# A change to a kernel

A Trainium2 kernel in Tile. Each change is traced through the code before it is run; then its result is given, and at the end why.

## The reference

~~~python
import numpy as np
import jax
import jax.numpy as jnp
def _softmax(x, axis=-1):
    return jax.nn.softmax(x, axis=axis)
def _gelu(x):
    return jax.nn.gelu(x, approximate=True)
def _silu(x):
    return jax.nn.silu(x)
def _sigmoid(x):
    return jax.nn.sigmoid(x)
def _layernorm(x, axis=-1, eps=1e-05):
    m = jnp.mean(x, axis=axis, keepdims=True)
    v = jnp.var(x, axis=axis, keepdims=True)
    return (x - m) / jnp.sqrt(v + eps)
def _scatter_add(tgt, idx, src, axis=0):
    return tgt.at[idx].add(src)
def _segment_sum(src, seg, n):
    return jax.ops.segment_sum(src, seg, n)
kernel_name = 'mk_adaln_d1_jaxref_r4_bd6188'
def setup_inputs(seed: int=0):
    np.random.seed(seed)
    _w = jnp.asarray
    def _L0_attn_setup():
        import jax, jax.numpy as jnp
        import numpy as np
        D_MODEL = 256
        N_HEADS = 16
        SEQ_LEN = 512
        BATCH = 4
        D_HEAD = D_MODEL // N_HEADS
        key = jax.random.key(seed)
        ks = jax.random.split(key, 5)
        s = 1.0 / np.sqrt(D_MODEL)
        x = jax.random.normal(ks[0], (BATCH, SEQ_LEN, D_MODEL), dtype=jnp.float32)
        W_qkv = jax.random.uniform(ks[1], (3 * D_MODEL, D_MODEL), jnp.float32, -s, s)
        b_qkv = jax.random.uniform(ks[2], (3 * D_MODEL,), jnp.float32, -s, s)
        W_o = jax.random.uniform(ks[3], (D_MODEL, D_MODEL), jnp.float32, -s, s)
        b_o = jax.random.uniform(ks[4], (D_MODEL,), jnp.float32, -s, s)
        return {'x': x, 'W_qkv': W_qkv, 'b_qkv': b_qkv, 'W_o': W_o, 'b_o': b_o}
    _L0_attn_in = _L0_attn_setup()
    def _L0_ffn_setup():
        import jax, jax.numpy as jnp
        import numpy as np
        D_MODEL, D_FF, N_EXPERTS, TOP_K = (256, 512, 8, 2)
        B, S = (2, 512)
        key = jax.random.key(seed)
        k1, k2, k3, k4 = jax.random.split(key, 4)
        scale = 0.02
        return {'x': jax.random.normal(k1, (B, S, D_MODEL), dtype=jnp.float32), 'gate_w': jax.random.normal(k2, (D_MODEL, N_EXPERTS), dtype=jnp.float32) * scale, 'w1': jax.random.normal(k3, (N_EXPERTS, D_MODEL, D_FF), dtype=jnp.float32) * scale, 'w2': jax.random.normal(k4, (N_EXPERTS, D_FF, D_MODEL), dtype=jnp.float32) * scale}
    _L0_ffn_in = _L0_ffn_setup()
    _L0_c = _w((lambda *s: np.random.randn(*s).astype(np.float32) * 0.05)(4, 256))
    _L0_wmod = _w((lambda *s: np.random.randn(*s).astype(np.float32) * 0.05)(256, 6 * 256) * 256 ** (-0.5))
    _d = {'L0_attn_x': _L0_attn_in['x'], 'L0_attn_W_qkv': _L0_attn_in['W_qkv'], 'L0_attn_b_qkv': _L0_attn_in['b_qkv'], 'L0_attn_W_o': _L0_attn_in['W_o'], 'L0_attn_b_o': _L0_attn_in['b_o'], 'L0_ffn_gate_w': _L0_ffn_in['gate_w'], 'L0_ffn_w1': _L0_ffn_in['w1'], 'L0_ffn_w2': _L0_ffn_in['w2'], 'L0_c': _L0_c, 'L0_wmod': _L0_wmod}
    _x0 = _d['L0_attn_x']
    _d['L0_attn_x'] = jax.random.normal(jax.random.fold_in(jax.random.key(seed), 1), (4, 1024, 256), dtype=_x0.dtype)
    del _x0
    return _d
def reference(L0_attn_x, L0_attn_W_qkv, L0_attn_b_qkv, L0_attn_W_o, L0_attn_b_o, L0_ffn_gate_w, L0_ffn_w1, L0_ffn_w2, L0_c, L0_wmod):
    def _L0_attn_ref(x, W_qkv, b_qkv, W_o, b_o):
        import jax, jax.numpy as jnp
        import numpy as np
        D_MODEL = 256
        N_HEADS = 16
        SEQ_LEN = 512
        BATCH = 4
        D_HEAD = D_MODEL // N_HEADS
        b, t, d = x.shape
        qkv = x @ W_qkv.T + b_qkv
        qkv = qkv.reshape(b, t, 3, N_HEADS, D_HEAD)
        Q, K, V = jnp.moveaxis(qkv, 2, 0)
        Q = Q.transpose(0, 2, 1, 3)
        K = K.transpose(0, 2, 1, 3)
        V = V.transpose(0, 2, 1, 3)
        scores = jnp.einsum('bhqd,bhkd->bhqk', Q, K) / np.sqrt(D_HEAD)
        causal = jnp.triu(jnp.full((t, t), -jnp.inf, dtype=scores.dtype), k=1)
        attn = jax.nn.softmax(scores + causal, axis=-1)
        O = jnp.einsum('bhqk,bhkd->bhqd', attn, V)
        O = O.transpose(0, 2, 1, 3).reshape(b, t, d)
        return O @ W_o.T + b_o
    def _L0_ffn_ref(x, gate_w, w1, w2):
        import jax, jax.numpy as jnp
        import numpy as np
        D_MODEL, D_FF, N_EXPERTS, TOP_K = (256, 512, 8, 2)
        B, S = (2, 512)
        router_logits = jnp.einsum('bsd,de->bse', x, gate_w)
        top_logits, top_idx = jax.lax.top_k(router_logits, TOP_K)
        top_w = jax.nn.softmax(top_logits, axis=-1)
        combine = jnp.sum(jax.nn.one_hot(top_idx, N_EXPERTS, dtype=x.dtype) * top_w[..., None], axis=-2)
        h = jax.nn.silu(jnp.einsum('bsd,edf->ebsf', x, w1))
        y = jnp.einsum('ebsf,efd->ebsd', h, w2)
        out = jnp.einsum('ebsd,bse->bsd', y, combine)
        return out
    x = L0_attn_x
    mod = (_silu(L0_c) @ L0_wmod).reshape(L0_c.shape[0], 6, 1, -1)
    sa, ca, ga, sb, cb, gb = (mod[:, 0], mod[:, 1], mod[:, 2], mod[:, 3], mod[:, 4], mod[:, 5])
    ga = (2 * (ga >= 0) - 1) * jnp.maximum(jnp.abs(ga), 0.25)
    gb = (2 * (gb >= 0) - 1) * jnp.maximum(jnp.abs(gb), 0.25)
    h = _layernorm(x, axis=-1) * (1 + ca) + sa
    x = x + ga * _L0_attn_ref(h, L0_attn_W_qkv, L0_attn_b_qkv, L0_attn_W_o, L0_attn_b_o)
    h = _layernorm(x, axis=-1) * (1 + cb) + sb
    x = x + gb * _L0_ffn_ref(h, L0_ffn_gate_w, L0_ffn_w1, L0_ffn_w2)
    return x
_drawn_inputs = setup_inputs
def setup_inputs(seed=0):
    import zlib
    import numpy as np
    out = dict(_drawn_inputs(seed))
    spreads = {}
    factors = {'L0_attn_W_qkv': 7.467,
     'L0_attn_b_qkv': 8.0,
     'L0_attn_W_o': 5.903,
     'L0_attn_b_o': 21.513,
     'L0_ffn_gate_w': 4.912,
     'L0_ffn_w1': 4.274,
     'L0_ffn_w2': 4.233,
     'L0_c': 3.062,
     'L0_wmod': 3.011}
    for name, (base, spread) in spreads.items():
        noise = np.random.default_rng([zlib.crc32(name.encode()), seed]).standard_normal(out[name].shape)
        drawn = base * np.exp(spread * noise) if base else spread * noise
        out[name] = jnp.asarray(drawn.astype(out[name].dtype))
    for name, factor in factors.items():
        out[name] = (out[name] * factor).astype(out[name].dtype)
    return out
~~~

## The kernel

This version passes the check below. Parts that the changes do not touch are left out, as marked.

~~~python
from collections import deque
from contextlib import ExitStack
import concourse.bass as bass
import concourse.tile as tile
from concourse import mybir
from concourse.masks import make_identity
from concourse._compat import with_exitstack
F32 = mybir.dt.float32
I32 = mybir.dt.int32
BF16 = mybir.dt.bfloat16
AF = mybir.ActivationFunctionType
ALU = mybir.AluOpType
AX = mybir.AxisListType
PSUM = bass.MemoryType.PSUM
DRAM = bass.MemoryType.DRAM
P = 128
D = 256
NDC = D // P
H = 16
DH = D // H
HW = 32
NQD = H * HW // P
E = 8
FF = 512
NFC = FF // P
BLK = 256
RW = D + 3
EPS = 1e-5
MASKED = -(2.0**127)
SCALE = 1.0 / DH**0.5
def layer_norm_pieces(nc, pool, x_b, eps, tag):
    nt = x_b.shape[1]
    mv = pool.tile([P, nt, 2], F32, tag=f"mv{tag}", name=f"mv{tag}")
    rs = pool.tile([P, nt], F32, tag=f"rs{tag}", name=f"rs{tag}")
    def stats(t):
        st = pool.tile([P, 6], F32, tag=f"st{tag}", name=f"st{tag}")
        nc.vector.bn_stats(st, x_b[:, t, :])
        nc.vector.bn_aggr(mv[:, t, :], st)
    def inverse():
        ve = pool.tile([P, nt], F32, tag=f"ve{tag}", name=f"ve{tag}")
        nc.vector.tensor_scalar(ve, mv[:, :, 1], EPS, None, ALU.add)
        nc.scalar.activation(rs, mv[:, :, 1], AF.Sqrt, bias=eps)
        nc.vector.reciprocal(rs, rs)
        nw = pool.tile([P, nt], F32, tag=f"nw{tag}", name=f"nw{tag}")
        nc.vector.tensor_tensor(nw, rs, rs, ALU.mult)
        nc.vector.tensor_tensor(nw, nw, ve, ALU.mult)
        nc.vector.tensor_scalar(nw, nw, -0.5, 1.5, ALU.mult, ALU.add)
        nc.vector.tensor_tensor(rs, rs, nw, ALU.mult)
    return (mv, rs), [lambda t=t: stats(t) for t in range(nt)] + [inverse]
def normalized(nc, pool, x_b, mv, rs, half, tag):
    xn = pool.tile([P, 4, D], F32, tag=f"xn{tag}", name=f"xn{tag}")
    for i in range(4):
        t = 4 * half + i
        nc.vector.tensor_scalar(
            xn[:, i, :], x_b[:, t, :], mv[:, t, 0:1], rs[:, t : t + 1], ALU.subtract, ALU.mult
        )
    return xn
def transposed(nc, ps, xn, dc, ident, out, scale, bias):
    for i in range(4):
        nc.tensor.transpose(ps[:, i * P : (i + 1) * P], xn[:, i, dc * P : (dc + 1) * P], ident)
    nc.scalar.activation(out, ps, AF.Identity, bias=bias, scale=scale)
# ... lines 62 to 79 left out
):
    nc = tc.nc
    B, T, _ = x.shape
    NT = T // P
    NH = T // 512
    NTOK = B * T
    NB = (2 * NTOK - E) // BLK + E
    EARLY = -(-(2 * (NTOK - T) - E * (BLK - 1)) // BLK)
    ROWS = NTOK + BLK
    JUNK = E * ROWS
    const = ctx.enter_context(tc.tile_pool(name="const", bufs=1))
    xpool = ctx.enter_context(tc.tile_pool(name="xpool", bufs=1))
    dram = ctx.enter_context(tc.tile_pool(name="dram", bufs=1, space=DRAM))
    slots = dram.tile([JUNK + BLK, RW], F32, name="slots")
    blank = dram.tile([BLK, RW], F32, name="blank")
    mods = dram.tile([B, 4, D], F32, name="mods")
    def ctile(shape, name, dtype=F32):
        return const.tile(shape, dtype, tag=name, name=name)
    xs = [xpool.tile([P, NT, D], F32, tag=f"x{b}", name=f"x{b}") for b in range(B)]
# ... lines 99 to 128 left out
    before, ones = ctile([P, P], "before"), ctile([P, P], "ones")
# ... lines 130 to 135 left out
    def counted(pattern, name, base=0, channel=0):
        shape = [P, *(n for _, n in pattern)]
        i = ctile(shape, name + "_i", I32)
        nc.gpsimd.iota(i, pattern=pattern, base=base, channel_multiplier=channel)
        f = ctile(shape, name)
        nc.gpsimd.tensor_copy(f, i)
        return i, f
# ... lines 143 to 160 left out
    with tc.tile_pool(name="setup", bufs=1) as sp, tc.tile_pool(name="setup2", bufs=2) as sp2, tc.tile_pool(
        name="setup_ps", bufs=2, space=PSUM
    ) as sps:
        sc = sp.tile([P, NDC, B], F32, name="sc")
        nc.scalar.dma_start(out=sc, in_=cT.rearrange("(c p) b -> p c b", p=P))
        wm = sp.tile([P, NDC, 6 * D], F32, name="wm")
        nc.scalar.dma_start(out=wm, in_=wmod.rearrange("(c p) n -> p c n", p=P))
        for w, w_s in ((wq, wq_s), (wk, wk_s)):
            padded = sp2.tile([P, NDC, H, HW], F32, name="padded")
# ... lines 170 to 172 left out
        ps_m = sps.tile([P, 4, B], F32, name="ps_m")
# ... lines 174 to 181 left out
        rest = sp.tile([B, 4, D], F32, name="rest")
        for n in range(2):
            ps_g = sps.tile([B, 512], F32, name="ps_g")
# ... lines 185 to 190 left out
        rows = sp.tile([B, 4, D], F32, name="rows")
        g = rest[:, 0:4:3, :]
        sg = sp.tile([B, 2, D], F32, name="sg")
        nc.gpsimd.tensor_scalar(sg, g, 0.0, 2.0, ALU.is_ge, ALU.mult)
        nc.vector.scalar_tensor_tensor(g, g, -1.0, g, ALU.mult, ALU.max)
        nc.vector.tensor_scalar(g, g, 0.25, None, ALU.max)
        nc.vector.scalar_tensor_tensor(rows[:, 0:2, :], sg, -1.0, g, ALU.add, ALU.mult)
        nc.gpsimd.tensor_scalar(rows[:, 2, :], rest[:, 2, :], 1.0, None, ALU.add)
        nc.gpsimd.tensor_copy(rows[:, 3, :], rest[:, 1, :])
        nc.scalar.dma_start(out=mods, in_=rows)
    with tc.tile_pool(name="fill", bufs=1) as fp:
        fill = fp.tile([P, BLK // P, RW], F32, name="fill")
# ... lines 203 to 206 left out
        for rows in (blank, slots[JUNK : JUNK + BLK, :]):
            nc.scalar.dma_start(out=rows.rearrange("(p j) d -> p j d", p=P), in_=fill)
    rp = ctx.enter_context(tc.tile_pool(name="rp", bufs=1))
    route = {}
    def tmp(name, shape, dtype=F32):
        return rp.tile(shape, dtype, tag=name, name=name)
    def apart(inst, group, others, reason):
        for o in others:
            tc.declare_no_dep(inst, group=o, reason=reason)
        tc.add_to_no_dep_group(group, inst)
    def in_order(inst):
        tc.keep_in_program_order(inst)
    def route_pieces(b, misc):
        def begin():
            route["md"] = tmp("md", [P, 2, D])
            for k in range(2):
                nc.sync.dma_start(out=route["md"][:, k, :], in_=mods[b, 2 + k, :].partition_broadcast(P))
            route["hr"] = tmp("hr", [P, NT, RW])
            route["lg"] = tmp("lg", [P, NT, E])
            route["ln"], route["ln_pieces"] = layer_norm_pieces(nc, rp, xs[b], eps, "b")
        def ln(*ks):
            for k in ks:
                route["ln_pieces"][k]()
        def row(t):
            mv, rs = route["ln"]
            r = route["hr"][:, t, 0:D]
            in_order(nc.vector.scalar_tensor_tensor(
                r, xs[b][:, t, :], mv[:, t, 0:1], route["md"][:, 0, :], ALU.subtract, ALU.mult
            ))
            nc.vector.scalar_tensor_tensor(r, r, rs[:, t : t + 1], route["md"][:, 1, :], ALU.mult, ALU.add)
        def turned(half, dc):
            if dc == 0:
                route["h2T"] = tmp("h2T", [P, NDC, 512])
            ps = misc()
            for i in range(4):
                nc.tensor.transpose(
                    ps[:, i * P : (i + 1) * P], route["hr"][:, 4 * half + i, dc * P : (dc + 1) * P], ident
                )
            nc.scalar.copy(route["h2T"][:, dc, :], ps)
        def logits(half):
            ps = misc()
            for i in range(4):
                for dc in range(NDC):
                    nc.tensor.matmul(
                        ps[:, i * E : (i + 1) * E], route["h2T"][:, dc, i * P : (i + 1) * P], gw[:, dc, :],
                        start=(dc == 0), stop=(dc == NDC - 1),
                    )
            nc.vector.tensor_copy(
                route["lg"][:, 4 * half : 4 * half + 4, :],
                ps[:, 0 : 4 * E].rearrange("p (i e) -> p i e", e=E),
            )
        def compare():
            lg = route["lg"]
            other = lg.unsqueeze(2).to_broadcast([P, NT, E, E])
            own = lg.unsqueeze(3).to_broadcast([P, NT, E, E])
            route["gt"], route["eq"] = tmp("gt", [P, NT, E, E]), tmp("eq", [P, NT, E, E])
            in_order(nc.vector.tensor_tensor(route["gt"], other, own, ALU.is_gt))
            nc.vector.tensor_tensor(route["eq"], other, own, ALU.is_equal)
        def count():
            gt, eq = route["gt"], route["eq"]
            in_order(nc.vector.tensor_tensor(eq, eq, lower.unsqueeze(1).to_broadcast([P, NT, E, E]), ALU.mult))
            nc.vector.tensor_tensor(gt, gt, eq, ALU.add)
        def ranks():
            route["rank"] = tmp("rank", [P, NT, E])
            in_order(nc.vector.tensor_reduce(route["rank"], route["gt"], AX.X, ALU.add))
            route["sels"], route["tops"] = [None] * 2, [None] * 2
            select(0)
        def select(k):
            route["sels"][k] = s = tmp(f"sel{k}", [P, NT, E])
            in_order(nc.vector.tensor_scalar(s, route["rank"], float(k), None, ALU.is_equal))
            pr = tmp("pr", [P, NT, E])
            nc.vector.tensor_tensor(pr, s, route["lg"], ALU.mult)
            route["tops"][k] = top = tmp(f"top{k}", [P, NT])
            nc.vector.tensor_reduce(top, pr, AX.X, ALU.add)
        def second():
            select(1)
            tops = route["tops"]
            route["ex"] = ex = tmp("ex", [P, NT])
            nc.vector.tensor_tensor(ex, tops[1], tops[0], ALU.subtract)
            nc.scalar.activation(ex, ex, AF.Exp)
        def shares():
            ex, wa = route["ex"], tmp("wa", [P, NT])
            in_order(nc.vector.tensor_scalar(wa, ex, 1.0, None, ALU.add))
            nc.vector.reciprocal(top_w[:, b, 0, :], wa)
            nc.vector.tensor_tensor(top_w[:, b, 1, :], top_w[:, b, 0, :], ex, ALU.mult)
            route["both"] = tmp("both", [P, NT, E])
            nc.vector.tensor_tensor(route["both"], route["sels"][0], route["sels"][1], ALU.add)
        def sums():
            if b > 0:
                in_order(nc.vector.tensor_copy(cumt[:, 0, :], cumt[:, NT, :]))
            for t in range(NT):
                nc.vector.tensor_tensor(cumt[:, t + 1, :], cumt[:, t, :], route["both"][:, t, :], ALU.add)
        def place():
            sels, both = route["sels"], route["both"]
            ps = misc()[:, 0 : NT * E]
# ... lines 302 to 311 left out
            route["slot"], route["sloti"] = slot, tmp("sloti", [P, 2, NT], I32)
        def send(k, t):
            hr, at = route["hr"], route["sloti"][:, k, t : t + 1]
            if t == 0:
                if k == 0:
                    in_order(nc.gpsimd.tensor_copy(hr[:, :, D].bitcast(I32), token[:, b, :]))
                    in_order(nc.gpsimd.tensor_copy(hr[:, :, D + 2], batch[:, b, :]))
                in_order(nc.gpsimd.tensor_copy(hr[:, :, D + 1], top_w[:, b, k, :]))
            in_order(nc.scalar.copy(at, route["slot"][:, k, t : t + 1]))
            sent = nc.gpsimd.indirect_dma_start(
                out=slots, out_offset=bass.IndirectOffsetOnAxis(ap=at, axis=0), in_=hr[:, t, :], in_offset=None,
            ).ins
            reason = "no two tokens have the same slot, and none has a slot of an earlier full block or a blank"
            if b < B - 1:
                apart(sent, "sent", ("sent",), reason)
            else:
                apart(sent, "last", ("sent", "last", "early", "blanks"), reason)
        work = [
            (begin,), (ln, 0, 1), (ln, 2, 3), (ln, 4, 5), (ln, 6, 7), (ln, NT),
            (row, 0), (row, 1), (row, 2), (row, 3), (row, 4, turned, 0, 0), (row, 5, turned, 0, 1),
            (row, 6, logits, 0), (row, 7), (turned, 1, 0), (turned, 1, 1), (logits, 1), (compare,),
            (count,), (ranks,), (second,), (shares,), (sums,), (place,),
        ]
        return [piece_of(w) for w in work], [lambda k=k, t=t: send(k, t) for k in range(2) for t in range(NT)]
    def piece_of(words):
        calls = []
        for w in words:
            if callable(w):
                calls.append((w, []))
            else:
                calls[-1][1].append(w)
        return lambda: [f(*a) for f, a in calls]
    def counts(misc):
        ps = misc()[:, 0:E]
        nc.tensor.matmul(ps, ones, cumt[:, NT, :], start=True, stop=True)
        count = tmp("count", [P, E])
        nc.vector.tensor_copy(count, ps)
        return count
    def n_blocks(count, least, name):
        n = NTOK // BLK
        first = tmp("first_n", [P, n])
        nc.vector.tensor_scalar(first, steps, float(least), None, ALU.add)
        more = tmp("more", [P, E, n])
        nc.vector.tensor_tensor(
            more, count.unsqueeze(2).to_broadcast([P, E, n]), first.unsqueeze(1).to_broadcast([P, E, n]), ALU.is_ge
        )
        nb = tmp(name, [P, E])
        nc.vector.tensor_reduce(nb, more, AX.X, ALU.add)
        return nb
    def ends_of(nb):
        ends = tmp("ends", [P, E, E])
        nc.vector.tensor_tensor(ends, nb.unsqueeze(1).to_broadcast([P, E, E]), upto, ALU.mult)
        end = tmp("end", [P, E])
        nc.vector.tensor_reduce(end, ends, AX.X, ALU.add)
        return end
    def fill_table(table, nb, end, skip):
# ... lines 368 to 377 left out
        nc.vector.tensor_tensor(width, width, nb, ALU.add)
        nc.vector.tensor_tensor(past, past, width.unsqueeze(1).to_broadcast([P, n, E]), ALU.mult)
        nc.vector.tensor_reduce(first, past, AX.X, ALU.add)
        nc.vector.scalar_tensor_tensor(first, blocks[:, 0:n], skip[:, 0:1], first, ALU.add, ALU.subtract)
        nc.vector.tensor_scalar(first, first, float(BLK), None, ALU.mult)
        nc.vector.tensor_scalar(live, expert, float(E), None, ALU.is_lt)
        nc.vector.tensor_tensor(first, first, live, ALU.mult)
        nc.vector.scalar_tensor_tensor(first, expert, float(ROWS), first, ALU.mult, ALU.add)
        nc.vector.tensor_scalar(expert, expert, float(E - 1), None, ALU.min)
        nc.vector.tensor_copy(table[:, 0, :], expert)
        nc.vector.tensor_copy(table[:, 1, :], first)
    def early_pieces(misc):
        def ends():
            route["full"] = n_blocks(counts(misc), BLK, "full")
            route["end"] = ends_of(route["full"])
        def table():
            nc.vector.memset(taken, 0.0)
            fill_table(tables[0], route["full"], route["end"], taken)
        def rest():
            ahead = tmp("ahead", [P, E])
            nc.vector.tensor_tensor(ahead, route["end"], route["full"], ALU.subtract)
            nc.vector.tensor_scalar(ahead, ahead, -1.0, float(EARLY), ALU.mult, ALU.add)
            nc.vector.tensor_scalar(ahead, ahead, 0.0, None, ALU.max)
            nc.vector.tensor_tensor(taken[:, 0:E], ahead, route["full"], ALU.min)
            nc.vector.tensor_copy(taken[:, E : E + 1], taken[:, E - 1 : E])
        return [ends, table, rest]
    def late_table(misc):
        route["count"] = count = counts(misc)
        at = tmp("blanks", [P, E])
        nc.vector.tensor_tensor(at, count, ebase, ALU.add)
        nc.vector.tensor_copy(blank_at, at)
        nb = n_blocks(count, 1, "part")
        nc.vector.tensor_tensor(nb, nb, taken[:, 0:E], ALU.subtract)
        fill_table(tables[1], nb, ends_of(nb), taken)
    def blanks(first):
        for e in (first, first + 1):
            r = nc.values_load(
                blank_at[0:1, e : e + 1], engines=[mybir.EngineType.SP], min_val=e * ROWS,
                max_val=e * ROWS + NTOK, skip_runtime_bounds_check_because="counts are made on the chip",
            )
            filled = nc.sync.dma_start(out=slots[bass.ds(r, BLK), :], in_=blank).ins
            apart(filled, "blanks", ("sent", "last", "early", "blanks"), "blanks lie behind the tokens")
    NJ = BLK // P
    gb = xs[0][:, 0:B, :]
    def number(i, k, top, engine):
        table, at = (tables[0], i) if i < EARLY else (tables[1], i - EARLY)
        return nc.values_load(
            table[0:1, k, at : at + 1], engines=[engine], min_val=0, max_val=top,
            skip_runtime_bounds_check_because="the table is made on the chip",
        )
    def fetch_rows(i, xb):
        r = number(i, 1, JUNK, mybir.EngineType.SP)
        got = nc.sync.dma_start(
            out=xb, in_=slots[bass.ds(r, BLK), :].rearrange("(p j) d -> p j d", j=NJ)
        ).ins
        if i < EARLY:
            apart(got, "early", ("last", "blanks"), "a full block has no later tokens and no blanks")
    def load_weights(i, wa, wb):
        e = number(i, 0, E - 1, mybir.EngineType.SP)
        nc.sync.dma_start(out=wa, in_=w1[bass.ds(e, 1)].rearrange("a (c p) f -> p (a c) f", p=P))
        nc.sync.dma_start(out=wb, in_=w2[bass.ds(e, 1)].rearrange("a (c p) d -> p (a c) d", p=P))
        return wa, wb
    def gates_of(xb, share, gs):
        nc.vector.tensor_tensor(
            share, batches, xb[:, :, D + 2 : D + 3].to_broadcast([P, NJ, B]), ALU.is_equal
        )
        nc.vector.tensor_tensor(share, share, xb[:, :, D + 1 : D + 2].to_broadcast([P, NJ, B]), ALU.mult)
        for j in range(NJ):
            nc.vector.tensor_scalar(gs[:, j, :], gb[:, 0, :], share[:, j, 0:1], None, ALU.mult)
            for b in range(1, B):
                nc.vector.scalar_tensor_tensor(
                    gs[:, j, :], gb[:, b, :], share[:, j, b : b + 1], gs[:, j, :], ALU.mult, ALU.add
                )
        return gs
    def turned(xb, ps, xt):
        for dc in range(NDC):
            for j in range(NJ):
                nc.tensor.transpose(ps[:, dc, j * P : (j + 1) * P], xb[:, j, dc * P : (dc + 1) * P], ident)
        nc.vector.tensor_copy(xt, ps)
        return xt
    def hidden(xt, w, bank, hs):
        for f2 in range(NFC // 2):
            ps = bank()
            for k in range(2):
                fc = 2 * f2 + k
                for dc in range(NDC):
                    nc.tensor.matmul(
                        ps[:, k, :], w[:, dc, fc * P : (fc + 1) * P], xt[:, dc, :],
                        start=(dc == 0), stop=(dc == NDC - 1),
                    )
            nc.scalar.activation(hs[:, 2 * f2 : 2 * f2 + 2, :], ps, AF.Silu)
        return hs
# ... lines 470 to 484 left out
    FIRST = 2
    with ExitStack() as actx:
        def pool(name, bufs, **kw):
            return actx.enter_context(tc.tile_pool(name=name, bufs=bufs, **kw))
# ... lines 489 to 498 left out
        dnp = actx.enter_context(tc.tile_pool(name="dnp", bufs=3, space=DRAM))
        ps_sc = pool("ps_sc", 7, space=PSUM)
        ps_av = pool("ps_av", 1, space=PSUM)
        def atile(shape, name):
            return apool.tile(shape, F32, tag=name, name=name)
        def load(ap_in, shape, name, eng=nc.sync):
            t = atile(shape, name)
            eng.dma_start(out=t, in_=ap_in)
            return t
# ... lines 508 to 518 left out
        wo_s = atile([P, 2, D], "wo_s")
# ... lines 520 to 522 left out
        bo_s = load(wo[DH : DH + 1, :].to_broadcast([P, D]), [P, D], "bo_s")
        nc.sync.dma_start(out=gw, in_=gate_w.rearrange("(c p) e -> p c e", p=P))
        NU = B * NQD
# ... lines 526 to 539 left out
        zrows = dnp.tile([4, T], F32, tag="zrows", name="zrows")
        nc.sync.dma_start(out=zrows, in_=qTs[0][0:4, :])
        st = {}
        def bank(name):
            return ps_sc.tile([P, 512], F32, tag="sc", name=name)
        def misc():
            return bank("ps_mi")
        def ln_pieces(b):
            def begin():
                st["ln", b], pieces = layer_norm_pieces(nc, small, xs[b], eps, "a")
                for f in pieces:
                    f()
                st["hT", b] = htp.tile([P, NDC, T], F32, tag="hT", name="hT")
            def piece(half, dc):
                def run():
                    if dc == 0:
                        st["xn", b] = normalized(nc, xnp, xs[b], *st["ln", b], half, "a")
                    transposed(
                        nc, misc(), st["xn", b], dc, ident,
                        st["hT", b][:, dc, half * 512 : (half + 1) * 512],
                        scale1[:, dc, b : b + 1], modT[:, dc, b : b + 1],
                    )
                return run
# ... lines 563 to 565 left out
            def piece(t):
                def run():
                    ps = misc()
                    for dc in range(NDC):
                        nc.tensor.matmul(
                            ps[:, 0:D], st["hT", b][:, dc, t * P : (t + 1) * P], wv_s[:, dc, :],
                            start=(dc == 0), stop=(dc == NDC - 1),
                        )
                    nc.vector.tensor_tensor(
                        vaug[b % 2][:, t, :, 0:DH],
                        ps[:, 0:D].rearrange("p (h d) -> p h d", d=DH),
                        bv_s.rearrange("p (h d) -> p h d", d=DH),
                        ALU.add,
                    )
                return run
            return [piece(t) for t in range(NT)]
        def qk_pieces(b, c):
            def piece(which, part):
                def run():
                    if part == 0:
                        st[which, b, c] = qkc.tile([P, T], F32, tag=which, name=which)
                    w = wq_s if which == "qc" else wk_s
                    cols = slice(part * 256, (part + 1) * 256)
                    ps = misc()[:, 0:256]
                    for dc in range(NDC):
                        nc.tensor.matmul(
                            ps, w[:, dc, c * P : (c + 1) * P], st["hT", b][:, dc, cols],
                            start=(dc == 0), stop=(dc == NDC - 1),
                        )
                    bias, scale = (bq_s, SCALE) if which == "qc" else (bk_s, 1.0)
                    nc.scalar.activation(
                        st[which, b, c][:, cols], ps, AF.Identity, bias=bias[:, c : c + 1], scale=scale
                    )
                return run
            return [piece(w, part) for part in range(T // 256) for w in ("qc", "kc")]
        def spread(u):
            def run():
                b, qd = divmod(u, NQD)
                nc.sync.dma_start(out=qTs[u % 3][DH : P : HW, :], in_=zrows)
                for src, dst in ((st["qc", b, qd // 2], qTs[u % 3]), (st["kc", b, qd // 2], kTs[u % 3])):
                    for j in range(4):
                        r = 64 * (qd % 2) + DH * j
                        nc.sync.dma_start(out=dst[HW * j : HW * j + DH, :], in_=src[r : r + DH, :])
            return run
# ... lines 610 to 612 left out
        def m_step(u, i, j):
# ... lines 614 to 623 left out
            if not last:
                if ("mf", u) not in st:
                    st["mf", u] = mxp.tile([P, 4, 4], F32, tag="mf", name="mf")
                nc.vector.tensor_reduce(st["mf", u][:, j, qt - 4 : qt - 3], ps, AX.X, ALU.max)
                return
            if ("mx", u, half) not in st:
                st["mx", u, half] = mxp.tile([P, 4, 4], F32, tag="mx", name="mx")
# ... lines 631 to 635 left out
        def max_rows(u, half):
            def run():
                ps = misc()[0:16, 0:P]
                nc.tensor.transpose(ps, st["mx", u, half].rearrange("p j i -> p (j i)"), ident)
                rows = mxp.tile([16, P], F32, tag="rows", name="rows")
                nc.scalar.copy(rows, ps)
                nc.sync.dma_start(
                    out=qTs[u % 3][DH : P : HW, half * 512 : (half + 1) * 512], in_=rows
                )
            return run
        s_steps = [(qb, kt) for qb in range(NH) for kt in range(4 * qb + 4)]
        def s_step(u, i, j):
            qb, kt = s_steps[i]
            r0 = max(0, kt - 4 * qb) * P
            n = 512 - r0
            ps = bank("ps_s")
            r = HW * j
            nc.tensor.matmul(
                ps[:, 0:n], kTs[u % 3][r : r + HW, kt * P : (kt + 1) * P],
                qTs[u % 3][r : r + HW, qb * 512 + r0 : (qb + 1) * 512], start=True, stop=kt < 4 * qb,
            )
            return ps
        def weigh(i, scores):
            qb, kt = s_steps[i]
            n = 512 - max(0, kt - 4 * qb) * P
            if kt >= 4 * qb:
                for ps in scores:
                    nc.tensor.matmul(ps[:, 0:P], qmask, unit, start=False, stop=True)
            return [exponential(ps, n) for ps in scores]
        def exponential(ps, n):
            pt = pp.tile([P, 512], F32, tag="pt", name="pt")
            nc.scalar.activation(pt[:, 0:n], ps[:, 0:n], AF.Exp)
            return pt
        def av_step(u, i, pts):
# ... lines 670 to 672 left out
            if kt == 0:
                st["av"] = ps_av.tile([P, 512], F32, tag="av", name="av")
# ... lines 675 to 683 left out
            ot = nrm.tile([P, 512], F32, tag="ot", name="ot")
            nc.scalar.copy(ot, av)
            if ("oc", b, qd // 2) not in st:
                st["oc", b, qd // 2] = ocp.tile([P, T], F32, tag="oc", name="oc")
            oc = st["oc", b, qd // 2]
            at = 64 * (qd % 2)
            sums = nrm.tile([P, 16], F32, tag="sums", name="sums")
# ... lines 691 to 694 left out
            def invert():
                in_order(nc.vector.reciprocal(sums, sums))
                inv = dnp.tile([4, 512], F32, tag="inv", name="inv")
                nc.sync.dma_start(out=inv.rearrange("j (c i) -> (j c) i", i=16), in_=sums)
                rec = nrm.tile([P, 512], F32, tag="rec", name="rec")
                nc.sync.dma_start(
                    out=rec[at : at + 64, :], in_=inv.unsqueeze(1).to_broadcast([4, DH, 512])
                )
                st["rec", u, qb] = rec
            def divide():
                rec = st.pop(("rec", u, qb))
                nc.gpsimd.tensor_tensor(
                    oc[at : at + 64, cols], oc[at : at + 64, cols], rec[at : at + 64, :], ALU.mult
                )
            return [invert, divide]
        def gate_pieces(b):
            def begin():
                st["ga"] = ga = wgp.tile([P, D], F32, tag="ga", name="ga")
                nc.sync.dma_start(out=ga, in_=mods[b, 0, :].partition_broadcast(P))
                st["wg", b] = wgp.tile([P, 2, D], F32, tag="wg", name="wg")
            def weigh():
                ga = st["ga"]
                in_order(nc.gpsimd.tensor_tensor(
                    st["wg", b], wo_s, ga.unsqueeze(1).to_broadcast([P, 2, D]), ALU.mult
                ))
                nc.gpsimd.tensor_tensor(ga, bo_s, ga, ALU.mult)
            def add(t):
                in_order(nc.gpsimd.tensor_tensor(xs[b][:, t, :], xs[b][:, t, :], st["ga"], ALU.add))
            return [begin, weigh] + [lambda t=t: add(t) for t in range(NT)]
        def wo_pieces(b):
            def piece(t):
                def run():
                    ps = misc()
                    for c in range(2):
                        nc.tensor.matmul(
                            ps[:, 0:D], st["oc", b, c][:, t * P : (t + 1) * P], st["wg", b][:, c, :],
                            start=(c == 0), stop=(c == 1),
                        )
                    nc.vector.tensor_tensor(xs[b][:, t, :], xs[b][:, t, :], ps[:, 0:D], ALU.add)
                    if t % 4 == 3:
                        at = slice(t - 3, t + 1)
                        begun = nc.sync.dma_start(out=out_view[b, :, at, :], in_=xs[b][:, at, :]).ins
                        if b < B - 1:
                            apart(begun, "begun", ("begun",), "each token is written once")
                        else:
                            others = "begun", "begun last", *(f"block{i}" for i in range(FIRST))
                            apart(begun, "begun last", others, "the first blocks have no tokens of the last batch")
                return run
            return [piece(t) for t in range(NT)]
# ... lines 744 to 753 left out
        def first_pieces():
            def load(i):
                w = xs[1 + i].rearrange("p t d -> p (t d)")
                kc = qkc.tile([P, T], F32, tag="kc", name="kc")
                xb = kc[:, 0 : NJ * RW].rearrange("p (j d) -> p j d", d=RW)
                fetch_rows(i, xb)
                half = NDC * FF
                wa, wb = load_weights(
                    i, w[:, 0:half].rearrange("p (c f) -> p c f", f=FF),
                    w[:, half : 2 * half].rearrange("p (c d) -> p c d", d=D),
                )
                first[i].update(xb=xb, wa=wa, wb=wb)
            def prepare(i):
                if i == 0:
                    h = st["first hs"] = htp.tile([P, NDC, T], F32, tag="hT", name="hT")
                    for k in range(FIRST):
                        first[k]["hs"] = h[:, k, :].rearrange("p (c n) -> p c n", n=BLK)
                    for name in ("xt", "y"):
                        qc = qkc.tile([P, T], F32, tag="qc", name="qc")
                        for k in range(FIRST):
                            first[k][name] = qc[:, 512 * k : 512 * (k + 1)].rearrange("p (a n) -> p a n", n=BLK)
                f = first[i]
                share = mxp.tile([P, 4, 4], F32, tag="mf", name="mf")[:, 0:NJ, 0:B]
                gs = xs[0][:, B + NJ * i : B + NJ * (i + 1), :]
                f["xt"] = turned(f["xb"], misc().rearrange("p (c n) -> p c n", n=BLK), f["xt"])
                f["gs"] = gates_of(f["xb"], share, gs)
            def loads():
                for i in range(FIRST):
                    load(i)
            return [*early_pieces(misc), loads, lambda: None] + [lambda i=i: prepare(i) for i in range(FIRST)]
        def first_hidden(i):
            f = first[i]
            hidden(f["xt"], f["wa"], lambda: misc().rearrange("p (c n) -> p c n", n=BLK), f["hs"])
        def first_answer(i):
            f = first[i]
            ps = misc().rearrange("p (j d) -> p j d", d=D)
            answered(i, f["xb"], f["hs"], f["wb"], f["gs"], ps, f["y"])
        todo = deque([max_rows(0, 1)])
        soon = deque()
        gates, choices, sends = deque(), deque(), deque()
        pending = None
        step = 0
        def finish(av):
            for k, f in enumerate(av_step(*av)):
                soon.append((step + 3 + 2 * k, f))
        for u in range(NU):
            b, qd = divmod(u, NQD)
            if u + 2 < NU:
                spread(u + 2)()
            if qd == 0 and b + 1 < B:
                st["rest"] = ln_pieces(b + 1) + qk_pieces(b + 1, 0), v_pieces(b + 1) + qk_pieces(b + 1, 1)
            if b + 1 < B:
                one, two = st["rest"]
                todo.extend((one[:10], one[10:], two[:10], two[10:])[qd])
            if qd == 1 and 0 < b < B - 1:
                todo.extend(wo_pieces(b - 1))
            if qd == 2 and b < B - 1:
                gates.extend(gate_pieces(b))
            if u == NU - 2:
                for k in range(B):
                    nc.sync.dma_start(out=gb[:, k, :], in_=mods[k, 1, :].partition_broadcast(P))
            if qd == 2 and 0 < b < B - 1:
                choices, sends = map(deque, route_pieces(b - 1, misc))
            for i in range(len(s_steps)):
                if (b, qd, i) == (B - 1, 0, 7):
                    todo.extend(wo_pieces(b - 1))
                if (b, qd, i) == (B - 1, 1, 2):
                    choices, sends = map(deque, route_pieces(b - 1, misc))
                    ends, table, rest, *loads = first_pieces()
                    for k, f in enumerate((ends, table, rest)):
                        sends[k] = lambda f=f, send=sends[k]: (send(), f())
                    sends.extend(loads)
                if (b, qd, i) == (B - 1, 1, 4):
                    gates.extend(gate_pieces(b))
                pts, scores = [], []
                for j in range(4):
                    scores.append(s_step(u, i, j))
                    if u + 1 < NU:
                        m_step(u + 1, i, (j + 2) % 4)
                    if j % 2:
                        pts.extend(weigh(i, scores[j - 1 :]))
                    if j == 1 and pending is not None:
                        finish(pending)
                if u + 1 < NU and m_steps[i] == (4, 0):
                    todo.appendleft(max_rows(u + 1, 0))
                pending = u, i, pts
                while soon and soon[0][0] <= step:
                    soon.popleft()[1]()
                if todo:
                    todo.popleft()()
                if gates:
                    gates.popleft()()
                sending = not choices
                for _ in range(2 if qd == NQD - 1 or b == B - 1 else 1):
                    if choices:
                        choices.popleft()()
                if sends and sending:
                    sends.popleft()()
                step += 1
            while b + 1 < B and len(todo) > 1:
                todo.popleft()()
            if u + 1 < NU:
                todo.appendleft(max_rows(u + 1, 1))
        finish(pending)
        late = wo_pieces(B - 1)
# ... lines 859 to 869 left out
    with ExitStack() as ectx:
        def pool(name, bufs, **kw):
            return ectx.enter_context(tc.tile_pool(name=name, bufs=bufs, **kw))
        AHEAD = 3
        LOADED = FIRST + E
# ... lines 875 to 884 left out
        w1_s = kept.tile([P, E, NDC, FF], F32, name="w1_s")
        w2_s = kept.tile([P, E, NFC, D], F32, name="w2_s")
        def misc():
            return ps_x.tile([P, 512], F32, tag="x", name="ps_r")
        def fetch(i):
            xb = xbp.tile([P, NJ, RW], F32, tag="xb", name="xb")
            fetch_rows(i, xb)
            if i < LOADED:
                return xb, *load_weights(i, *weights())
            return xb, lambda: number(i, 0, E - 1, mybir.EngineType.Activation), None
        def weights():
            wa = wp.tile([P, NDC, FF], F32, tag="wa", name="wa")
            return wa, wp.tile([P, NFC, D], F32, tag="wb", name="wb")
        def copied(number):
            e = number()
            wa, wb = weights()
            nc.scalar.copy(wa, w1_s[:, bass.ds(e, 1)].rearrange("p a c f -> p (a c) f"))
            nc.scalar.copy(wb, w2_s[:, bass.ds(e, 1)].rearrange("p a c d -> p (a c) d"))
            return wa, wb
        choices, sends = route_pieces(B - 1, misc)
        sends = deque(choices + sends + [lambda: late_table(misc)])
        sends.extend(lambda e=e: blanks(e) for e in range(0, E, 2))
        def send_on():
            if sends:
                sends.popleft()()
        fetched = deque(fetch(i) for i in range(FIRST, FIRST + AHEAD))
        ready, last = None, None
        for i in range(FIRST, NB + 2):
            if i == EARLY - AHEAD:
                while sends:
                    sends.popleft()()
            if i < NB:
                xb, wa, wb = fetched.popleft()
                if i >= LOADED:
                    wa, wb = copied(wa)
                xt = turned(
                    xb, ps_x.tile([P, NDC, BLK], F32, tag="x", name="ps_x"),
                    xtp.tile([P, NDC, BLK], F32, tag="xt", name="xt"),
                )
                gs = gates_of(
                    xb, gp.tile([P, NJ, B], F32, tag="share", name="share"),
                    gp.tile([P, NJ, D], F32, tag="gs", name="gs"),
# ... lines 927 to 935 left out
            if ready is not None and i <= NB:
                xt1, xb1, wa1, wb1, gs1 = ready
                hs = hidden(
                    xt1, wa1, lambda: ps_h.tile([P, 2, BLK], F32, tag="h", name="ps_h"),
                    hp.tile([P, NFC, BLK], F32, tag="hs", name="hs"),
                )
            send_on()
            if last is not None:
                answered(
                    *last, ps_y.tile([P, NJ, D], F32, tag="y", name="ps_y"),
                    yp.tile([P, NJ, D], F32, tag="y", name="y"),
                )
            if i < FIRST + 4:
                send_on()
            last = (i, xb1, hs, wb1, gs1) if ready is not None and i <= NB else None
            ready = new
def kernel(**inputs):
    import numpy as np
    import concourse.bacc as bacc
    from concourse.bass_utils import run_bass_kernel_spmd
    a = {k[3:]: np.asarray(v) for k, v in inputs.items()}
    def by_head(m):
        padded = np.zeros((H, HW, m.shape[1]), m.dtype)
        padded[:, :DH] = m.reshape(H, DH, -1)
        return padded
    w_qkv, b_qkv = a["attn_W_qkv"], a["attn_b_qkv"][:, None]
    bk = by_head(b_qkv[D : 2 * D])
    bk[:, DH] = 1.0
    wo = by_head(np.ascontiguousarray(a["attn_W_o"].T))
    wo[0, DH] = a["attn_b_o"]
    laid = {
        "x": a["attn_x"],
        "wq": by_head(w_qkv[:D]).reshape(H * HW, D).T,
        "wk": by_head(w_qkv[D : 2 * D]).reshape(H * HW, D).T,
        "wv": w_qkv[2 * D :].T,
        "bq": by_head(b_qkv[:D]).reshape(NQD, P).T,
        "bk": bk.reshape(NQD, P).T,
        "bv": a["attn_b_qkv"][2 * D :],
        "wo": wo.reshape(H * HW, D),
        "cT": a["c"].T,
        "wmod": a["wmod"],
        "gate_w": a["ffn_gate_w"],
        "w1": a["ffn_w1"],
        "w2": a["ffn_w2"],
    }
    nc = bacc.Bacc("TRN2", target_bir_lowering=False, num_devices=1)
    arrays, args = {}, []
    for name, v in laid.items():
        v = np.ascontiguousarray(v)
        arrays[f"in_{name}_dram"] = v
        args.append(
            nc.dram_tensor(f"in_{name}_dram", v.shape, mybir.dt.from_np(v.dtype), kind="ExternalInput").ap()
        )
    args.append(nc.dram_tensor("out_0_dram", laid["x"].shape, F32, kind="ExternalOutput").ap())
    with tile.TileContext(nc) as tc:
        adaln_block_kernel(tc, *args)
    r = run_bass_kernel_spmd(nc, [arrays], core_ids=[0])
    return r.results[0]["out_0_dram"]
~~~

## The check

Each version is built for the chip and then run in the instruction-level simulator with its race detector on. The run must end, and the outputs must be finite and agree with the reference within bounds. A version can fail by a data race, a semaphore race, a deadlock, NaN or inf, wrong values, a read of memory that it has not written, or a refusal by the build. The simulator fills memory that was never written with NaN and refuses most reads of bytes that still belong to an earlier tile. Tile gives a tile its slot at its first write; tiles of one tag take their slots in the order in which the code first writes them, while other ready work may be reordered; a deadlock over slots is found when the kernel is built. The race detector takes semaphore waits and drains, with what follows from them, as order. Queue order serves between TensorE's matmuls and transposes, except in the row-tile case below; on another engine it does not order a compute instruction's write after an earlier compute instruction's read, whatever the distance. It also counts as data races, when nothing orders them, two engines on one PSUM bank and 32-partition quadrant, reads included; two matmuls from different row tiles of one tiling mode into one bank and quadrant; and two Pool instructions in which different Q7 cores both read or both write the same 16 partitions, the cores being counted from each operand's start partition. A wait on an engine's compute instruction covers its earlier compute instructions. Most reads of SBUF or PSUM bytes last written under another tensor's name are refused, padding included.

## Change 1, to the kernel above

~~~diff
--- before.py
+++ after.py
@@ -207,7 +207,6 @@
         for rows in (blank, slots[JUNK : JUNK + BLK, :]):
             nc.scalar.dma_start(out=rows.rearrange("(p j) d -> p j d", p=P), in_=fill)
     rp = ctx.enter_context(tc.tile_pool(name="rp", bufs=1))
-    route = {}
     def tmp(name, shape, dtype=F32):
         return rp.tile(shape, dtype, tag=name, name=name)
     def apart(inst, group, others, reason):
@@ -217,17 +216,18 @@
     def in_order(inst):
         tc.keep_in_program_order(inst)
     def route_pieces(b, misc):
+        route = {}
         def begin():
             route["md"] = tmp("md", [P, 2, D])
             for k in range(2):
                 nc.sync.dma_start(out=route["md"][:, k, :], in_=mods[b, 2 + k, :].partition_broadcast(P))
-            route["hr"] = tmp("hr", [P, NT, RW])
-            route["lg"] = tmp("lg", [P, NT, E])
             route["ln"], route["ln_pieces"] = layer_norm_pieces(nc, rp, xs[b], eps, "b")
         def ln(*ks):
             for k in ks:
                 route["ln_pieces"][k]()
         def row(t):
+            if t == 0:
+                route["hr"], route["lg"] = tmp("hr", [P, NT, RW]), tmp("lg", [P, NT, E])
             mv, rs = route["ln"]
             r = route["hr"][:, t, 0:D]
             in_order(nc.vector.scalar_tensor_tensor(
@@ -327,12 +327,12 @@
             else:
                 apart(sent, "last", ("sent", "last", "early", "blanks"), reason)
         work = [
-            (begin,), (ln, 0, 1), (ln, 2, 3), (ln, 4, 5), (ln, 6, 7), (ln, NT),
+            (begin, ln, 0, 1), (ln, 2, 3), (ln, 4, 5), (ln, 6, 7), (ln, NT),
             (row, 0), (row, 1), (row, 2), (row, 3), (row, 4, turned, 0, 0), (row, 5, turned, 0, 1),
             (row, 6, logits, 0), (row, 7), (turned, 1, 0), (turned, 1, 1), (logits, 1), (compare,),
-            (count,), (ranks,), (second,), (shares,), (sums,), (place,),
+            (count,), (ranks,), (second,), (shares,), (sums,), (place, send, 0, 0),
         ]
-        return [piece_of(w) for w in work], [lambda k=k, t=t: send(k, t) for k in range(2) for t in range(NT)]
+        return [piece_of(w) for w in work], [lambda k=k, t=t: send(k, t) for k in range(2) for t in range(NT) if (k, t) != (0, 0)]
     def piece_of(words):
         calls = []
         for w in words:
@@ -387,6 +387,7 @@
         nc.vector.tensor_copy(table[:, 0, :], expert)
         nc.vector.tensor_copy(table[:, 1, :], first)
     def early_pieces(misc):
+        route = {}
         def ends():
             route["full"] = n_blocks(counts(misc), BLK, "full")
             route["end"] = ends_of(route["full"])
@@ -402,7 +403,7 @@
             nc.vector.tensor_copy(taken[:, E : E + 1], taken[:, E - 1 : E])
         return [ends, table, rest]
     def late_table(misc):
-        route["count"] = count = counts(misc)
+        count = counts(misc)
         at = tmp("blanks", [P, E])
         nc.vector.tensor_tensor(at, count, ebase, ALU.add)
         nc.vector.tensor_copy(blank_at, at)
@@ -708,19 +709,19 @@
                 )
             return [invert, divide]
         def gate_pieces(b):
-            def begin():
+            def load():
                 st["ga"] = ga = wgp.tile([P, D], F32, tag="ga", name="ga")
                 nc.sync.dma_start(out=ga, in_=mods[b, 0, :].partition_broadcast(P))
+            def gate_bias():
+                in_order(nc.vector.tensor_tensor(st["ga"], bo_s, st["ga"], ALU.mult))
+            def add(t):
+                in_order(nc.vector.tensor_tensor(xs[b][:, t, :], xs[b][:, t, :], st["ga"], ALU.add))
+            def weigh():
                 st["wg", b] = wgp.tile([P, 2, D], F32, tag="wg", name="wg")
-            def weigh():
-                ga = st["ga"]
-                in_order(nc.gpsimd.tensor_tensor(
-                    st["wg", b], wo_s, ga.unsqueeze(1).to_broadcast([P, 2, D]), ALU.mult
-                ))
-                nc.gpsimd.tensor_tensor(ga, bo_s, ga, ALU.mult)
-            def add(t):
-                in_order(nc.gpsimd.tensor_tensor(xs[b][:, t, :], xs[b][:, t, :], st["ga"], ALU.add))
-            return [begin, weigh] + [lambda t=t: add(t) for t in range(NT)]
+                nc.gpsimd.tensor_tensor(
+                    st["wg", b], wo_s, st["ga"].unsqueeze(1).to_broadcast([P, 2, D]), ALU.mult
+                )
+            return [load, gate_bias] + [lambda t=t: add(t) for t in range(NT)], [load, weigh]
         def wo_pieces(b):
             def piece(t):
                 def run():
@@ -807,8 +808,11 @@
                 todo.extend((one[:10], one[10:], two[:10], two[10:])[qd])
             if qd == 1 and 0 < b < B - 1:
                 todo.extend(wo_pieces(b - 1))
+            if qd == 0:
+                biases, weights = gate_pieces(b)
+                gates.extend(biases)
             if qd == 2 and b < B - 1:
-                gates.extend(gate_pieces(b))
+                gates.extend(weights)
             if u == NU - 2:
                 for k in range(B):
                     nc.sync.dma_start(out=gb[:, k, :], in_=mods[k, 1, :].partition_broadcast(P))
@@ -817,14 +821,16 @@
             for i in range(len(s_steps)):
                 if (b, qd, i) == (B - 1, 0, 7):
                     todo.extend(wo_pieces(b - 1))
+                if (b, qd, i) == (B - 1, 0, 8):
+                    choices, last = map(deque, route_pieces(b - 1, misc))
                 if (b, qd, i) == (B - 1, 1, 2):
-                    choices, sends = map(deque, route_pieces(b - 1, misc))
+                    sends = last
                     ends, table, rest, *loads = first_pieces()
                     for k, f in enumerate((ends, table, rest)):
                         sends[k] = lambda f=f, send=sends[k]: (send(), f())
                     sends.extend(loads)
                 if (b, qd, i) == (B - 1, 1, 4):
-                    gates.extend(gate_pieces(b))
+                    gates.extend(weights)
                 pts, scores = [], []
                 for j in range(4):
                     scores.append(s_step(u, i, j))
@@ -839,13 +845,15 @@
                 pending = u, i, pts
                 while soon and soon[0][0] <= step:
                     soon.popleft()[1]()
-                if todo:
-                    todo.popleft()()
+                for _ in range(2 if (b, qd) == (B - 1, 0) else 1):
+                    if todo:
+                        todo.popleft()()
                 if gates:
                     gates.popleft()()
-                sending = not choices
-                for _ in range(2 if qd == NQD - 1 or b == B - 1 else 1):
-                    if choices:
+                early = b == B - 1 and (qd, i) < (1, 2)
+                sending = early or not choices
+                for _ in range(2 - i % 2 if b == B - 1 and not early else 1):
+                    if choices and not (early and len(choices) < 19):
                         choices.popleft()()
                 if sends and sending:
                     sends.popleft()()
@@ -902,7 +910,8 @@
             nc.scalar.copy(wb, w2_s[:, bass.ds(e, 1)].rearrange("p a c d -> p (a c) d"))
             return wa, wb
         choices, sends = route_pieces(B - 1, misc)
-        sends = deque(choices + sends + [lambda: late_table(misc)])
+        pairs = [(choices[k], choices[k + 1]) for k in range(0, len(choices) - 1, 2)] + [choices[-1:]]
+        sends = deque([lambda fs=fs: [f() for f in fs] for fs in pairs] + sends + [lambda: late_table(misc)])
         sends.extend(lambda e=e: blanks(e) for e in range(0, E, 2))
         def send_on():
             if sends:
@@ -945,8 +954,7 @@
                     *last, ps_y.tile([P, NJ, D], F32, tag="y", name="ps_y"),
                     yp.tile([P, NJ, D], F32, tag="y", name="y"),
                 )
-            if i < FIRST + 4:
-                send_on()
+            send_on()
             last = (i, xb1, hs, wb1, gs1) if ready is not None and i <= NB else None
             ready = new
 def kernel(**inputs):
~~~

### Trace

1. Hunks, in order.
 a. `route = {}` moves from the kernel body into `route_pieces`; `hr` and `lg` are made in `row(0)` instead of `begin` (pool `rp`, bufs=1, tags `hr`, `lg`).
 b. `work`: `begin` joins `ln 0 1`, and `send(0, 0)` joins `place`. Pieces go from 24 to 23 and sends from 16 to 15.
 c. `early_pieces` has its own `route`; `late_table` no longer stores `count`.
 d. `gate_pieces` returns two lists. Bias multiply and adds go from Pool to Vector; `weigh` stays on Pool without `in_order`; tag `ga` is loaded twice per batch.
 e. Biases queue at `qd == 0` and weights at the old places.
 f. Route of batch 2 begins at (3,0,8), its sends held in `last`; the stepping rates change.
 g. Last section: choices run in pairs, and the `send_on()` after `answered` is called in every iteration.

2. Constants. T=1024, NT=8, NQD=4, NU=16. `s_steps` has 4+8=12 entries per unit. NB=8184//256+8=39. EARLY=ceil(4104/256)=17.

3. Name scoping. Do all readers of `route` still find their keys? `ends` writes `full` and `end`, and `table` and `rest` read them from the same dict. `place` writes `slot` and `sloti`, read by `send` of the same call. `route["count"]` has no printed reader. Parts of `place`, `fill_table` and lines 859 to 869 are left out; nothing is assumed of them. The name `weights` is bound to a list in the loop and rebound by `def weights()` before `fetch` first runs, so the closure gets the function. `last` is reset by `ready, last = None, None`.

4. `piece_of`. `(begin, ln, 0, 1)` gives calls `begin()` then `ln(0, 1)`; `begin` sets `ln_pieces` first. `(place, send, 0, 0)` gives `place()` then `send(0, 0)`; `sloti` exists by then. Send (0,0) still does the `t == 0, k == 0` copies of the columns D, D+1, D+2 before any DMA. The remaining sends are k=0, t=1..7 and then k=1, t=0..7, so the rewrite of column D+1 still comes after all eight k=0 sends. Every column of `hr` is written before it is sent.

5. Are the old sends lost at `sends = last`, or overtaken by the new `hr`? Route(1) starts at u=10 (b=2, qd=2). One choice per step: 12 in qd=2, 11 in qd=3 at i=0..10. At i=11 `not choices` holds, so one send goes and 14 remain. In b=3, `early` is true for (qd,i)<(1,2), so `sending` is true even after the choices are replaced at i=8. Steps i=0..11 take 12, and qd=1 i=0 and 1 take the last two. At (1,2) the deque is empty when it is replaced. The count is exact, with nothing to spare.

6. How far do the new choices go in that window? 23 pieces; the guard stops at `len(choices) < 19`. Pops happen at lengths 23, 22, 21, 20, 19: i=8, 9, 10, 11 and qd=1 i=0. That is begin with the five statistics pieces; `row(0)` is not among them. At i=1 the length is 18 and nothing is popped. So `row(0)`, the first write of the new `hr`, comes at (1,2), after the last old send in code. A slot wait on `hr` then points backward only. Had `hr` been written by `begin`, that would not hold, but the moved allocation makes the first write come late anyway. Tags `md`, `mvb`, `rsb` were last read by route(1)'s own rows and `stb` by its statistics, long past; `sloti` is written in `place`, after the old sends.

7. Is xs[2] final when its statistics are read? `wo_pieces(2)` joins `todo` at i=7 and two pieces run per step, ahead of `choices`. Leftovers (`max_rows` and at most one old piece) go at i=0. Where `m_steps[i] == (4, 0)` falls is unseen; even if it takes one place at i=7, the finished rows after step 8+k number at least 3+2k, while the statistics need 2k+2. The bias adds of batch 2 ran at b=2, qd=0. The attention heads of u=11 finish at step 144, with `invert` at 147 and `divide` at 149, i=5, before i=7. Closed by `range(2 if (b, qd) == (B - 1, 0) else 1)` standing before the choices.

8. Do the earlier bias adds spoil the attention's input? The adds alter xs[b] in u=4b, i=2..9. For b≥1 `ln_pieces(b)` stands in `one`, queued in batch b-1 and drained by `while b + 1 < B and len(todo) > 1`, which can leave just one piece of the last list, a `qk` piece that reads `hT`. For b=0 the preparation is partly unseen, but `todo = deque([max_rows(0, 1)])` leaves no normalization of batch 0 in the loop, and unit 0 needs K and Q beforehand. Tile's dependencies order the Vector add after those reads.

9. `ga`. Load, `gate_bias` in place, eight adds, all one per step, i=0..9 of qd=0. At qd=2 (or (3,1,4)) a second `ga` is loaded with the raw gate, and `weigh` reads that. Unlike before, the bias copy is no longer derived after `weigh`, but the fresh load gives `weigh` the unmultiplied row. The result is xs + ga·bo as before, and wo·ga. Each older `ga` has all its readers earlier in code. `wg` of batch 3 is first written at (3,1,5), after `wo_pieces(2)` ended by i=10 or 11. Operands are SBUF fp32 [P,256] from partition 0, legal on Vector and with both inputs in one quadrant.

10. Overwriting xs[2] by `load(i)`. From (1,2) the 18 choices go 2 at even i and 1 at odd: 15 in i=2..11, then 2 and 1 in qd=2 i=0, 1. Sends start at qd=2 i=2; 15+4=19 entries end at qd=3 i=8, inside the loop. `loads` is the 16th, at qd=3 i=5, after all `row` reads of xs[2], and `gb` was loaded at u=14 before `prepare`. `ends` is wrapped with send (0,1) and comes after `sums`, so `cumt[:, NT, :]` is the running total through batch 2.

11. Last section. 23 choices: 11 pairs cover 0..21, and `[choices[-1:]]` holds piece 22 alone. With 15 sends, the table and four blanks: 32 entries. Printed `send_on` calls before i=14 number up to 24 over i=2..13; the flush at `EARLY - AHEAD` = 14 would run any rest before block 17 is fetched from `tables[1]`. The order inside is unchanged, so tags of `rp` are taken in the same order as before. The groups passed to `apart` are unchanged.

12. In-order chains. Vector's bias multiply and adds are now in the Vector order instead of Pool's. Each depends on the `ga` DMA and on earlier readers of xs[b], all standing earlier in code; no wait on something later was found, so no cycle. Cross-engine waits are left to Tile.

13. Weighing. No fault found. The riskiest access is the new `hr` of route(2) while route(1)'s sends are still queued; `not (early and len(choices) < 19)` together with the exact fourteen sends closes it. The remaining doubt lies in the left-out lines and the scheduler. The forecast is a pass.

Verdict before the run: it passes the check (chance of passing: 86 in 100).

### Result

The version passed the check.

## Why change 1 passed

A near version produced NaN or inf:

~~~text
NonfiniteError: slots_63 has 7252 nan elements, 10.9375%
~~~

From that version to this one:

~~~diff
--- before.py
+++ after.py
@@ -846,11 +846,12 @@
                 while soon and soon[0][0] <= step:
                     soon.popleft()[1]()
-                if todo:
-                    todo.popleft()()
+                for _ in range(2 if (b, qd) == (B - 1, 0) else 1):
+                    if todo:
+                        todo.popleft()()
                 if gates:
                     gates.popleft()()
-                early = (b, qd) == (B - 1, 0)
+                early = b == B - 1 and (qd, i) < (1, 2)
                 sending = early or not choices
-                for _ in range(2 - i % 2 if b == B - 1 and qd > 0 else 1):
+                for _ in range(2 - i % 2 if b == B - 1 and not early else 1):
                     if choices and not (early and len(choices) < 19):
                         choices.popleft()()
~~~

Batch 1's queue still holds 14 of its 15 sends when batch 3 begins, and `sends = last` at (3,1,2) throws away whatever remains. `early = b == B - 1 and (qd, i) < (1, 2)` with `sending = early or not choices` gives 12 sends in qd 0 and two at qd 1, i = 0 and 1: exactly 14.

The near version's `early = (b, qd) == (B - 1, 0)` ended after qd 0. Four route pieces had run, 19 choices remained, so `not choices` was false at i = 0 and 1. The last two sends, k = 1 with t = 6 and 7, were dropped: 256 slot rows never written. The message fits: 7252 = 28 × 259, that is 28 of 256 rows of `RW` elements, or 10.9375%. Which read it names is likely one fetched block.

The same hunk also runs two `todo` pieces per step. With one, the second statistics piece at i = 9 would want tiles 2 and 3 when at most three `wo_pieces(2)` had run. That would give wrong values (not run separately).

The rule comes from the code's own queue count; the NaN fill is the simulator's.

On a chip. No chip run of this version is shown, and a pass in the simulator leaves that open.

The trace in hindsight. The forecast was right. Step 5 decided it: 14 sends left and 14 places, the count the near version misses by two. Step 7's bound, at least 3+2k finished rows against 2k+2 needed, recounts correctly and closes the other half of the same hunk.

Step 6 is false where it says "the moved allocation makes the first write come late anyway": the old `begin` only called `tmp("hr", ...)` without writing, so the first write was in `row(0)` either way. What holds `row(0)` back is the guard `len(choices) < 19`, as that step's own count shows. The same step is also loose where it says `sloti` is written in `place`: `place` only makes the tile, and its first write is `nc.scalar.copy(at, ...)` in `send`, which still comes after the old sends.

Steps 3, 7 and 8 leave parts to unprinted lines, among them `place`, `m_steps` and batch 0's preparation; the pass settles those doubts for the simulator.

To carry over. When a change replaces a work queue at a fixed loop step, count the entries left and the places that drain them up to that step; also check that producer pieces queued elsewhere run at least as fast as the pieces that read their results.
